# A change to a kernel

A Trainium2 kernel in raw Bass. Each change is traced through the code before it is run; then its result is given, and at the end why.

## The inputs

The reference program's inputs, by name, type and shape:

~~~text
x: float32 [8, 512, 512]
ctx_768: float32 [8, 512, 384]
L0_xattn_Wv: float32 [256, 512]
L0_xattn_bv: float32 [256]
L0_xattn_Wt: float32 [256, 384]
L0_xattn_bt: float32 [256]
L0_ffn_w1: float32 [2048, 512]
L0_ffn_conv_w: float32 [2048, 1, 3]
L0_ffn_conv_b: float32 [2048]
L0_ffn_w2: float32 [512, 2048]
L1_xattn_w_q: float32 [512, 512]
L1_xattn_b_q: float32 [512]
L1_xattn_w_k: float32 [384, 512]
L1_xattn_b_k: float32 [512]
L1_xattn_w_v: float32 [384, 512]
L1_xattn_b_v: float32 [512]
L1_xattn_w_o: float32 [512, 512]
L1_xattn_b_o: float32 [512]
L1_ffn_W_r: float32 [512, 512]
L1_ffn_W_k: float32 [512, 512]
L1_ffn_W_v: float32 [512, 512]
L1_ffn_mu_r: float32 [512]
L1_ffn_mu_k: float32 [512]
~~~

## The kernel

This version passes the check below. Parts that the changes do not touch are left out, as marked.

~~~python
from contextlib import ExitStack
import numpy as np
import concourse.bass as bass
from concourse import mybir
F32 = mybir.dt.float32
F16 = mybir.dt.float16
BF16 = mybir.dt.bfloat16
ALU = mybir.AluOpType
ACT = mybir.ActivationFunctionType
AX = mybir.AxisListType
P = 128
B, S, D = 8, 512, 512
DC, H0, F = 384, 256, 2048
NH, DH = 16, 32
TT = S // P
KD, KC, KH, KF = D // P, DC // P, H0 // P, F // P
# ... lines 17 to 28 left out
    def wait(self, eng, b, k):
        n = self.count(b, k)
        if isinstance(n, int) and n <= 1 + self.base:
            return
        eng.wait_ge(self.sem, n)
        if not isinstance(n, int) and eng.engine in (mybir.EngineType.Pool, mybir.EngineType.DVE, mybir.EngineType.SP):
            eng.nop(nofuse=True)
def starts():
    each = lambda names, value: {n: value for n in names.split()}
# ... lines 38 to 50 left out
def program(nc, x_d, ctx_d, wv_d, bv_d, wt_d, bt_d, w1_d, cw_d, cb_d, w2_d,
            wq_d, bq_d, wk_d, bk_d, wvv_d, bvv_d, wo_d, bo_d, wr_d, wkk_d, wvo_d, mur_d, muk_d, out_d):
    with ExitStack() as ctx:
# ... lines 54 to 77 left out
        with ExitStack() as ffn:
# ... lines 79 to 81 left out
            env.update(w1q=raw[0][:, 0:KD * F // 2].bitcast(F16), cb=fm("cb", [P, KF]), cwm=fm("cwm", [P, 3 * KF]),
# ... lines 83 to 99 left out
def norm_tools(env, a, sem, tally, load=None, parts=False):
# ... lines 101 to 130 left out
    def chunk(e, b, c, bank, src=None):
        for q in range(TT):
            last = e.transpose(bank[:, q * P:(q + 1) * P], (src or z)[:, q, c * P:(c + 1) * P], env["ident"][:, :])
        last.then_inc(s_T.sem, 1)
    def tensor(e, b, T, free, ready=None, src=None):
        (ready or s_z).wait(e, b, TT)
        for c in range(KD):
            free.wait(e, b, max(c - 1, 0))
            chunk(e, b, c, T[c % 2], src)
    if parts:
        return stats, moments, normalise, pool, chunk, tensor, s_T, s_z, s_rstd
# ... lines 142 to 161 left out
def cosine_attention(env, x_d, ctx_d, wv_d, bv_d, wt_d, bt_d, raw, w1_d, w2_d, cw_d, cb_d):
    nc, X, tile, banks, ident, ones = (env[k] for k in ("nc", "X", "tile", "banks", "ident", "ones"))
    with ExitStack() as ctx:
# ... lines 165 to 179 left out
        cw = sb("cw", [P, 3 * KF])
# ... lines 181 to 192 left out
        s_zh, s_zl = tally("zh", KD), tally("zl", KD)
# ... lines 194 to 201 left out
        stats, moments, normalise, ln_p, chunk, ln_t, s_T, s_z, s_rstd = norm_tools(env, a, sem, tally, s_x, parts=True)
# ... lines 203 to 233 left out
        def _(e):
# ... lines 235 to 245 left out
            def split(b, i):
# ... lines 247 to 263 left out
            def step(b, last):
                split(b, 0)
                split(b, 1)
# ... lines 267 to 269 left out
                split(b, 2)
                split(b, 3)
# ... lines 272 to 278 left out
        def _(e):
            def high(b, c):
                s_proj.wait(e, b, 0)
                s_T.wait(e, b, c + 1)
                e.activation(zh[:, c, :], T[c][:, :], ACT.Copy).then_inc(s_zh.sem, 1)
# ... lines 284 to 321 left out
            for c in range(KD):
                high(0, c)
# ... lines 324 to 340 left out
            def step(b, last):
# ... lines 342 to 352 left out
                if not last:
# ... lines 354 to 357 left out
                    for c in range(KD):
                        high(b + 1, c)
# ... lines 360 to 364 left out
        def _(e):
            def low(b, c):
                s_zh.wait(e, b, c + 1)
                e.tensor_tensor(zl[:, c, :], T[c][:, :], zh[:, c, :], ALU.subtract).then_inc(s_zl.sem, 1)
# ... lines 369 to 404 left out
            def low_f(c):
                s_zh.wait(e, B, c + 1)
                e.tensor_tensor(zl[:, c, :], T[c][:, :], zh[:, c, :], ALU.subtract).then_inc(s_zl.sem, 1)
# ... lines 408 to 432 left out
            for c in range(KD):
                low(0, c)
            def step(b, last):
# ... lines 436 to 460 left out
                for c in range(KD):
                    if not last:
                        low(b + 1, c)
# ... lines 464 to 474 left out
        def _(e):
            e.wait_ge(s_const, 4)
            def project(b, i):
# ... lines 478 to 481 left out
                if i == KH:
                    s_zl.wait(e, b, KD)
# ... lines 484 to 527 left out
                    last = e.matmul(DB[q][:, :], pl[:, m, rows], ph[:, KH + m, :], start=False, stop=(m == KH - 1))
                last.then_inc(s_dot.sem, 1)
            def total(i):
                e.wait_ge(s_ws, sum(PARTS) + 2 if i else PARTS[0] + 1)
                s_root.wait(e, B - 1 if i else 2, 2)
                e.matmul(NV[:, 8 + i:9 + i], ones[:, :], totals[:, i:i + 1], start=True, stop=True).then_inc(s_wp, 1)
            def transposed(b, c, prev=None):
                if c == 0:
                    if b == B:
                        s_r2.wait(e, 0, TT)
                    else:
                        s_z.wait(e, b, TT)
                if prev is not None and c < 2:
                    s_zl.wait(e, prev, c + 1)
                if prev is not None and c >= 2:
                    s_y.wait(e, prev, c - 1)
                (f_chunk if b == B else chunk)(e, 0 if b == B else b, c, T[c])
            for c in range(KD):
                transposed(0, c)
            e.wait_ge(s_lo, 1)
            def step(b, last):
                for i in range(2 * KH):
                    project(b, i)
                    if b == 3 and i == 0:
                        total(0)
                norms_t(b)
                dots_high(b, 0)
                dots_high(b, 1)
                norms_v(b, (0, 1))
                norms_v(b, (2, 3))
                dots_high(b, 2)
                dots_high(b, 3)
                for q in range(TT):
                    dots_low(b, q)
                if last:
                    total(1)
                for c in range(KD):
                    transposed(b + 1, c, b)
            steps(e, step)
def ternary_ffn(env, raw, w2_d, ctx_d, wq_d, wk_d):
    nc, X, banks, ident, ones = (env[k] for k in ("nc", "X", "banks", "ident", "ones"))
    tile = lambda b, q: env["tile"](0 if isinstance(b, int) and b == B else b, q)
    with ExitStack() as ctx:
        sb = lambda n, shape, dt=F32: ctx.enter_context(nc.sbuf_tensor("f_" + n, shape, dt))
        sem = lambda n: env["sems"]["f"][n]
        tally = lambda n, per, by=1: Tally(sem(n), per, by)
        z, mv, rstd = (env["f"][k] for k in ("z", "mv", "rstd"))
        am, s1, rs1, s_am, s_r1, s_r2 = (env[k] for k in ("am", "s1", "rs1", "f_am", "f_r1", "f_r2"))
        w1q, cb, cwm, wm, wr, nround, round_c = (env[k] for k in ("w1q", "cb", "cwm", "wm", "wr", "nround", "round_c"))
        w2q = sb("w2q", [P, KF * D], F16)
        w1raw, w2raw = raw
        NG, NQ = 8, 8
        pairs = w1raw[:, KD * F // 2:].rearrange("p (j s i) -> p j s i", s=S, i=2)
        gq = w2raw[:, 0:NQ * S].rearrange("p (j s) -> p j s", s=S)
        whole16 = w2raw[:, 0:NQ * S].bitcast(F16).rearrange("p (j s t) -> p j s t", s=S, t=2)
        others = w2raw[:, NQ * S:].rearrange("p (j s i) -> p j s i", s=S, i=2)
        zz, wq, wkv, cf, ch = (env[k] for k in ("zz", "wq", "wkv", "cf", "ch"))
        zh = lambda odd, c: (zz, wq)[odd][:, c * S:(c + 1) * S]
        zl = lambda odd, c: (zz, wq)[odd][:, (KD + c) * S:(KD + c + 1) * S]
        raw_q = w1q[:, 0:2 * KD * D].bitcast(F32)
        raw_k = w1q[:, 2 * KD * D:2 * (KD + KC) * D].bitcast(F32)
        next_h = (wq[:, 0:KD * D], wkv[:, 0:KC * D])
        next_l = (wq[:, KD * D:2 * KD * D], wkv[:, KC * D:2 * KC * D])
        nmr = sb("nmr", [P, TT])
        am2, q2, s2, rs2 = sb("am2", [P, TT]), sb("q2", [P, TT]), sb("s2", [P, TT]), sb("rs2", [P, 2, TT])
        slot32 = lambda x, k: env[x][:, 2 * k * S:2 * (k + 1) * S].bitcast(F32)
# ... lines 594 to 601 stand in the diff
        GROUPS = ((0, NG), (NG, 14), (14, KF))
        SHIFT = 1536.0
        RAISE = ROUND + 0x6600
        y = [slot32("wkv", 4), slot32("wkv", 5), slot32("cx", 0), slot32("cx", 1)]
        t = env["cx"][:, 2 * KC * S:4 * KC * S].bitcast(F32).rearrange("p (n s) -> p n s", s=S)
        shift = sb("shift", [P, 1])
        ident16, nshift, w2sum = sb("ident16", [P, P], F16), sb("nshift", [P, P], F16), sb("w2sum", [P, D], F16)
        HB, AB, OB = banks[0:3], banks[3], banks[4:8]
        NHB = len(HB)
        s_wd, s_ws, s_wt, s_wq, s_c = (sem(n) for n in ("wd", "ws", "wt", "wq", "c"))
        s_zh, s_zl = tally("zh", KD), tally("zl", KD)
        s_h, s_y, s_c1, s_g = (tally(n, KF) for n in ("h", "y", "c1", "g"))
        s_t, s_c3, s_pk = tally("t", NSPLIT), tally("c3", NSPLIT), tally("pk", 2 * len(GROUPS) - 1)
        s_c2 = tally("c2", len(DIRECT))
        s_aT, s_am2, s_rs2, s_bc, s_s2b = (tally(n, k) for n, k in
                                                 (("aT", 1), ("am2", 3), ("rs2", 1), ("bc", 1), ("s2b", 1)))
        s_u, s_gq = tally("u", KF), tally("gq", KF - len(BY_ACT))
        s_nmr, s_ga = tally("nmr", 2), tally("ga", len(BY_ACT))
        s_l2, s_res = tally("l2", KF + TT - 1), tally("res", TT)
        s_tm = sem("tm")
        stats, moments, normalise, ln_p, chunk, ln_t, s_T, s_z, s_rstd = env["f_norm"]
        def g(odd, j):
            return (others if odd and j < NG else pairs)[:, j // 2, :, j % 2]
        nsplit = lambda j: sum(i not in DIRECT for i in range(j))
        ndirect = lambda j: sum(i in DIRECT for i in range(j))
        on_act = lambda r: r in BY_ACT
# ... lines 628 to 634 stand in the diff
        def rounded(e, b, r):
            if on_act(r):
                s_ga.wait(e, b, nact(r + 1))
            else:
                s_gq.wait(e, b, r + 1 - nact(r + 1))
        def slot(e, b, r):
            if r < NQ:
                s_l2.wait(e, b - 1, r + NQ + 1 if r + NQ + 1 < KF else s_l2.per)
            else:
                s_l2.wait(e, b, r - NQ + 1)
        def steps(e, step, unrolled=False):
            step(0, 0, False, False, True, True)
            step(1, 1, True, False, True, True)
            if unrolled:
                for b in range(2, B - 2):
                    step(b, b % 2, True, True, True, True)
            else:
                with e.Fori(1, B // 2 - 1) as pair:
                    step(pair * 2, 0, True, True, True, True)
                    step(pair * 2 + 1, 1, True, True, True, True)
            step(B - 2, 0, True, True, True, True)
            step(B - 1, 1, True, True, False, False, True)
        block = ctx.enter_context(nc.Block())
        @block.sync
        def _(e):
            credit(e, env, "s")
            credit(e, env, "m")
            s_h.wait(e, B - 1, KF)
            for r, d in ((raw_q, wq_d), (raw_k, wk_d)):
                e.dma_start(r.rearrange("p (c n) -> p c n", n=D), d.rearrange("(c p) n -> p c n", p=P)).then_inc(s_wd, 16)
            e.wait_ge(s_wd, 32)
            s_g.wait(e, B - 1, KF)
            s_pk.wait(e, B - 1, s_pk.per)
            e.dma_start(cf, ctx_d[0:DC, :].rearrange("(c p) s -> p c s", p=P)).then_inc(s_wd, 16)
        @block.gpsimd
        def _(e):
            e.memset(shift[:, :], RAISE).then_inc(s_c, 1)
            e.memset(nshift[:, :], -SHIFT).then_inc(s_c, 1)
            def scaled(b, odd, r):
                if r == 0:
                    s_s2b.wait(e, b, 1)
                o = g(odd, ORDER[r])
                e.tensor_tensor(o, o, s2b[:, :], ALU.mult).then_inc(s_u.sem, 1)
            def tap(b, odd, j):
                s_t.wait(e, b, nsplit(j + 1))
                s_c1.wait(e, b, j + 1)
                o = y[j % NY][:, 0:S - 1]
                e.tensor_tensor(o, o, t[:, (nsplit(j) + odd) % NTP, 0:S - 1], ALU.add).then_inc(s_c3.sem, 1)
            def centre(b):
                s_rstd.wait(e, b, 1)
                e.tensor_tensor(nmr[:, :], mv[:, :, 0], rstd[:, :], ALU.mult).then_inc(s_nmr.sem, 1)
                s_nmr.wait(e, b, 1)
                e.tensor_scalar(nmr[:, :], nmr[:, :], -1.0, None, ALU.mult).then_inc(s_nmr.sem, 1)
            def step(b, odd, has_a, has_c, ahead, ahead2, extra=False):
                for j in range(KF):
                    if has_c:
                        for r in in_step(lambda r: SCALED[r] - KF, j):
                            scaled(b - 2, odd, r)
                    if has_a:
                        for r in in_step(lambda r: SCALED[r], j):
                            scaled(b - 1, 1 - odd, r)
                    if ahead2 and j == 9:
                        ln_p(e, b + 2)
                        centre(b + 2)
                    if j not in DIRECT:
                        tap(b, odd, j)
# ... lines 701 to 707 stand in the diff
            def high(b, odd, c, bank):
                s_h.wait(e, b - 1, 0)
                s_T.wait(e, b, c + 1)
                e.activation(zh(odd, c), bank[:, :], ACT.Copy).then_inc(s_zh.sem, 1)
            def middle(b, odd, j):
                s_g.wait(e, b, j - NY + 1)
                s_h.wait(e, b, j + 1)
                e.activation(y[j % NY], hb(odd, j), ACT.Identity, bias=cb[:, j:j + 1],
                             scale=cwm[:, 3 * j + 1:3 * j + 2]).then_inc(s_y.sem, 1)
            def late(b, odd, j):
                p = nsplit(j)
                s_c3.wait(e, b, p + 1 - NTP if odd or p >= NTP else min(p - 1, 0))
                e.activation(t[:, (p + odd) % NTP, 0:S - 1], hb(odd, j)[:, 1:S], ACT.Copy,
                             scale=cwm[:, 3 * j + 2:3 * j + 3]).then_inc(s_t.sem, 1)
            def silu(b, odd, j, reused):
                if j in DIRECT:
                    s_c1.wait(e, b, j + 1)
                else:
                    s_c3.wait(e, b, nsplit(j + 1))
                if reused:
                    if j < NG:
                        rounded(e, b - 2, NG + j)
                    else:
                        rounded(e, b - 1, j - NG)
                e.activation(g(odd, j), y[j % NY], ACT.Silu).then_inc(s_g.sem, 1)
            def whole(b, odd, r):
                slot(e, b, r)
                s_u.wait(e, b, r + 1)
                e.activation(gq[:, r % NQ, :], g(odd, ORDER[r]), ACT.Copy, bias=RAISE).then_inc(s_ga.sem, 1)
            def rescaled(b, q):
                s_am.wait(e, b, 3)
                e.activation(z[:, q, :], z[:, q, :], ACT.Copy, scale=s1[:, q:q + 1], bias=ROUND)\
                    .then_inc(s_r1.sem, 1)
            def normalised(b, q):
                s_nmr.wait(e, b, 2)
                s_T.wait(e, b, 0)
                e.activation(z[:, q, :], tile(b, q), ACT.Identity, bias=nmr[:, q:q + 1], scale=rstd[:, q:q + 1])\
                    .then_inc(s_z.sem, 1)
            def spread_out(b):
                s_u.wait(e, b, 0)
                s_bc.wait(e, b, 1)
                e.activation(s2b[:, :], AB[:, :], ACT.Copy).then_inc(s_s2b.sem, 1)
            def settled(i):
                e.wait_ge(s_wt, 2 * (i + 1))
                last = e.activation(w2q[:, i * F:(i + 1) * F], w2raw[:, i * F:(i + 1) * F], ACT.Copy, bias=-ROUND)
                if i == KD - 1:
                    last.then_inc(s_wq, 1)
            def step(b, odd, has_a, has_c, ahead, ahead2, extra=False):
                for j in range(KF):
                    mine = []
                    if has_c:
                        mine += [(b - 2, odd, r) for r in in_step(lambda r: act_step(r) - KF, j) if on_act(r)]
                    if has_a:
                        mine += [(b - 1, 1 - odd, r) for r in in_step(act_step, j) if on_act(r)]
                    middle(b, odd, j)
                    if j not in DIRECT:
                        late(b, odd, j)
                    for m in mine:
                        whole(*m)
                    if j >= 2:
                        silu(b, odd, j - 2, has_c if j - 2 < NG else has_a)
                    elif has_a:
                        silu(b - 1, 1 - odd, KF - 2 + j, has_c)
                    if has_a and j == 7:
                        spread_out(b - 1)
                    if not has_a and j < TT:
                        normalised(1, j)
                    if not has_a and j in (4, 6, 8, 10):
                        settled(j // 2 - 2)
                    if has_a and not has_c and j == 1:
                        e.wait_ge(s_ws, 1)
                        e.activation(w2sum[:, :], AB[:, :], ACT.Copy).then_inc(s_wq, 1)
                    if ahead2 and j >= 12:
                        normalised(b + 2, j - 12)
                    late_by = 0 if has_a else 2
                    if ahead and j - late_by in (4, 5):
# ... lines 784 to 797 stand in the diff
            for n, r in enumerate((raw_q, raw_k)):
                e.activation(next_h[n], r, ACT.Copy, scale=WS).then_inc(s_wq, 1)
            spread_out(B - 1)
            for r in range(KF):
                e.wait_ge(s_tm, r + 1)
                slot(e, B - 1, r)
                e.activation(gq[:, r % NQ, :], g(1, ORDER[r]), ACT.Copy, bias=RAISE).then_inc(s_ga.sem, 1)
            e.wait_ge(s_wd, 48)
            s_c3.wait(e, B - 1, NSPLIT)
            e.activation(ch, cf, ACT.Copy).then_inc(s_wq, 1)
        @block.vector
        def _(e):
            def ratio(i):
                piece = w2raw[:, i * F:(i + 1) * F]
                e.tensor_scalar(piece, piece, wr[:, 1:2], 1.0, ALU.mult, ALU.min).then_inc(s_wt, 1)
            def ternary(i):
                piece = w2raw[:, i * F:(i + 1) * F]
                e.wait_ge(s_wt, 2 * i + 1)
                e.tensor_scalar(piece, piece, -1.0, ROUND, ALU.max, ALU.add).then_inc(s_wt, 1)
            def token_scales(b):
                s_z.wait(e, b, TT)
                e.tensor_reduce(am[:, :], z[:, :, :], AX.X, ALU.max, apply_absolute_value=True).then_inc(s_am.sem, 1)
                s_am.wait(e, b, 1)
                e.tensor_scalar(rs1[:, :], am[:, :], 1e-5, 1.0 / 127.0, ALU.max, ALU.mult).then_inc(s_am.sem, 1)
                s_am.wait(e, b, 2)
                e.reciprocal(s1[:, :], rs1[:, :]).then_inc(s_am.sem, 1)
            def rescale(b, q):
                s_r1.wait(e, b, q + 1)
                e.tensor_scalar(z[:, q, :], z[:, q, :], ROUND, rs1[:, q:q + 1], ALU.subtract, ALU.mult)\
                    .then_inc(s_r2.sem, 1)
            def low(b, odd, c, bank):
                s_zh.wait(e, b, c + 1)
                e.tensor_tensor(zl(odd, c), bank[:, :], zh(odd, c), ALU.subtract).then_inc(s_zl.sem, 1)
            def whole(b, odd, r):
                slot(e, b, r)
                s_u.wait(e, b, r + 1)
                e.tensor_scalar(gq[:, r % NQ, :], g(odd, ORDER[r]), RAISE, None, ALU.add).then_inc(s_gq.sem, 1)
            def taps(b, odd, j):
                s_y.wait(e, b, j + 1)
                h, o = hb(odd, j), y[j % NY]
                if j in DIRECT:
                    e.scalar_tensor_tensor(o[:, 0:S - 1], h[:, 1:S], cwm[:, 3 * j + 2:3 * j + 3], o[:, 0:S - 1],
                                           ALU.mult, ALU.add).then_inc(s_c2.sem, 1)
                    s_c2.wait(e, b, ndirect(j + 1))
                else:
                    s_t.wait(e, b, nsplit(j + 1))
                e.scalar_tensor_tensor(o[:, 1:S], h[:, 0:S - 1], cwm[:, 3 * j:3 * j + 1], o[:, 1:S],
                                       ALU.mult, ALU.add).then_inc(s_c1.sem, 1)
            def largest(b, odd, k):
                lo, hi = GROUPS[k]
                s_g.wait(e, b, hi)
                if k == 0:
                    s_aT.wait(e, b, 0)
                    s_pk.wait(e, b, 0)
                elif k > 1:
                    s_pk.wait(e, b, 2 * k - 1)
                src = others if odd and k == 0 else pairs
                e.tensor_reduce(part[:, :] if k else top[:, :], src[:, lo // 2:hi // 2, :, :].rearrange("p j s i -> p s j i"),
                                AX.XY, ALU.max, apply_absolute_value=True).then_inc(s_pk.sem, 1)
                if k:
                    s_pk.wait(e, b, 2 * k)
                    e.tensor_tensor(top[:, :], top[:, :], part[:, :], ALU.max).then_inc(s_pk.sem, 1)
            def scales(b):
                s_aT.wait(e, b, 1)
                e.tensor_reduce(am2[:, :], AB[:, :].rearrange("p (q n) -> p q n", n=P), AX.X, ALU.max)\
                    .then_inc(s_am2.sem, 1)
                s_am2.wait(e, b, 1)
                e.tensor_scalar(q2[:, :], am2[:, :], 1e-5, 1.0 / 127.0, ALU.max, ALU.mult).then_inc(s_am2.sem, 1)
                s_am2.wait(e, b, 2)
                s_bc.wait(e, b, 0)
                e.reciprocal(s2[:, :], q2[:, :]).then_inc(s_am2.sem, 1)
            def residual(b, odd, q):
                s_rs2.wait(e, b, 1)
                s_l2.wait(e, b, KF + q)
                e.scalar_tensor_tensor(tile(b, q), OB[q][:, :], rs2[:, odd, q:q + 1], tile(b, q),
                                       ALU.mult, ALU.add).then_inc(s_res.sem, 1)
            def back(b, odd):
                s_am2.wait(e, b, 2)
                s_res.wait(e, b - 1, 0)
                e.tensor_scalar(rs2[:, odd, :], q2[:, :], wm[:, 1:2], None, ALU.mult)\
                    .then_inc(s_rs2.sem, 1)
            def step(b, odd, has_a, has_c, ahead, ahead2, extra=False):
                for j in range(KF):
                    taps(b, odd, j)
                    if has_c:
                        for r in in_step(lambda r: dve_step(r) - KF, j):
                            if not on_act(r):
                                whole(b - 2, odd, r)
                    if has_a:
                        for r in in_step(dve_step, j):
                            if not on_act(r):
                                whole(b - 1, 1 - odd, r)
                    if not has_a and j < 2 * KD:
                        (ternary if j % 2 else ratio)(j // 2)
                    if ahead and j == (0 if has_a else 3):
                        token_scales(b + 1)
                    if has_a and j == 1:
                        largest(b - 1, 1 - odd, 2)
                    if has_a and j == 3:
                        scales(b - 1)
                        back(b - 1, 1 - odd)
                    late_by = 0 if has_a else 2
                    if ahead and j - late_by in (4, 5):
                        rescale(b + 1, 2 * (j - late_by - 4))
# ... lines 902 to 913 stand in the diff
                        for q in in_step(lambda q: (4, 5, 6, 6)[q] if q < TT else -1, j):
                            stats(e, b + 2, q)
                        if j == 7:
                            moments(e, b + 2)
            for q in range(TT):
                stats(e, 1, q)
# ... lines 920 to 925 stand in the diff
            back(B - 1, 1)
            for q in range(TT):
                residual(B - 2, 0, q)
            e.wait_ge(s_s2b.sem, s_s2b.count(B - 1, 1))
            for r in range(KF):
                o = g(1, ORDER[r])
                e.tensor_tensor(o, o, s2b[:, :], ALU.mult).then_inc(s_tm, 1)
            s_T.wait(e, B, KD)
            for n, r in enumerate((raw_q, raw_k)):
                e.wait_ge(s_wq, 3 + n)
                e.scalar_tensor_tensor(next_l[n], r, WS, next_h[n], ALU.mult, ALU.subtract).then_inc(s_tm, 1)
            for q in range(TT):
                residual(B - 1, 1, q)
        @block.tensor
        def _(e):
            def linear1(b, odd, j):
                if j == 0:
                    s_zl.wait(e, b, KD)
                s_c1.wait(e, b, j + 1 - NHB if odd or j >= NHB else min(j - 1, 0))
                for c in range(KD):
                    cols = slice(c * F + j * P, c * F + (j + 1) * P)
                    e.matmul(hb(odd, j), w1q[:, cols], zh(odd, c), start=(c == 0), stop=False)
                    last = e.matmul(hb(odd, j), w1q[:, cols], zl(odd, c), start=False, stop=(c == KD - 1))
                last.then_inc(s_h.sem, 1)
            def maxima(b):
                s_pk.wait(e, b, s_pk.per)
                for q in range(TT):
                    last = e.transpose(AB[:, q * P:(q + 1) * P], top[:, q * P:(q + 1) * P], ident[:, :])
                last.then_inc(s_aT.sem, 1)
            def spread(b):
                s_am2.wait(e, b, 3)
                for q in range(TT):
                    last = e.matmul(AB[:, q * P:(q + 1) * P], s2[:, q:q + 1].to_broadcast([P, P]), ident[:, :],
                                    start=True, stop=True)
                last.then_inc(s_bc.sem, 1)
            def unshift():
                for q in range(TT):
                    e.matmul(OB[q][:, :], nshift[:, :], w2sum[:, :], start=True, stop=False)
            def products(r):
                for q in range(TT):
                    last = e.matmul(OB[q][:, :], whole16[:, r % NQ, q * P:(q + 1) * P, 0], w2q[:, ORDER[r] * D:(ORDER[r] + 1) * D],
# ... lines 967 to 999 stand in the diff
                        last.then_inc(s_ws, 1)
                    if has_a and j == 4:
                        if not has_c:
                            e.wait_ge(s_wq, 2)
                        maxima(b - 1)
# ... lines 1005 to 1014 stand in the diff
                linear2(B - 2, r)
            spread(B - 1)
            s_res.wait(e, B - 1, 0)
            unshift()
            for r in range(KF):
                e.wait_ge(s_ga.sem, s_ga.count(B - 1, r + 1))
                products(r)
def softmax_attention(env, ctx_d, bq_d, bk_d, wv_d, bv_d, wo_d, bo_d, wr_d, wkk_d, mur_d, muk_d):
    nc, X, tile, banks, pairs, ident, ones = (env[k] for k in ("nc", "X", "tile", "banks", "pairs", "ident", "ones"))
    UNITS = 4 * TT
    NSH = 12
    Q_AT = ((-1, -1, 1, 3), (-1, -1, 1, 3), (0, 1, 2, 3), (0, 1, 2, 3))
    K_AT = ((3, 5, 7), (5, 7, 7), (7, 7.5, 11), (3, 3.5, 5))
    V_AT = ({2: (7, 7.5, 9, 11), 3: (11.5, 11.5, 13, 15)}, {}, {}, {0: (7, 7, 9, 11), 1: (11, 11.5, 13, 15)})
    T_AT = (8, 11, 11.5, 14)
    O_AT = ({}, {3: ((0, 0),), 7.5: ((0, 1),), 9: ((0, 2),), 11: ((0, 3),), 12: ((1, 0),), 13: ((1, 1),), 15: ((1, 2),)},
            {-1: ((1, 3),), 3: ((2, 0),), 5: ((2, 1),), 7: ((2, 2),), 9: ((2, 3),), 11: ((3, 0),), 11.5: ((3, 1),), 13: ((3, 2),)},
            {-1: ((3, 3),)})
    RES_AT = ({}, {12: 0}, {0: 1, 9: 2}, {0: 3})
    STATS_AT, MOMENTS_AT, NORM_AT = {0: (0, 1, 2), 4: (3,)}, 4, (0, 1, 2, 3)
    DN_TILE, AN_AT = (1, 1, 1, 2), 12
    RC_AT = ({4: (0,), 8: (1,)}, {4: (0,), 10: (1,)}, {4: (0,), 10: (1,)}, {8: (0,), 12: (1,)})
    MIX_UNITS, XF_UNITS = (2, 4, 8, 10, 13), (3, 5, 9, 11)
    SLOT = (0, 4, 8, 4)
    END_BANK, END_UNITS = (6, 7, 2, 3), (8, 10, 12, 14)
    with ExitStack() as ctx:
        sb = lambda n, shape, dt=F32: ctx.enter_context(nc.sbuf_tensor("s_" + n, shape, dt))
        sem = lambda n: env["sems"]["s"][n]
        tally = lambda n, per, by=1: Tally(sem(n), per, by)
        z = sb("z", [P, TT, D])
        a = dict(st=sb("st", [P, TT, 6]), mv=sb("mv", [P, TT, 2]), ve=sb("ve", [P, TT]), rstd=sb("rstd", [P, TT]),
                 z=z)
        zz, cx, wq, wkv, mu, omu = (env[k] for k in ("zz", "cx", "wq", "wkv", "mu", "omu"))
        rows_of, zh, zl, cf, ch, cl = (env[k] for k in ("rows_of", "zh", "zl", "cf", "ch", "cl"))
        qkh = (rows_of(cx, 4 * KC, 4 * KC + 2), sb("qkh", [P, 2, S], F16))
        qkl = rows_of(cx, 4 * KC + 2, 4 * KC + 4)
        part_w = lambda x, k, i: x[:, i * k * D:(i + 1) * k * D]
        wh = dict(q=part_w(wq, KD, 0), k=part_w(wkv, KC, 0), v=part_w(wkv, KC, 2), o=sb("woh", [P, KD * D], F16)[:, :])
        wl = dict(q=part_w(wq, KD, 1), k=part_w(wkv, KC, 1), v=part_w(wkv, KC, 3), o=sb("wol", [P, KD * D], F16)[:, :])
        bq, bk, bv, bo = sb("bq", [P, NG]), sb("bk", [P, NG]), sb("bv", [P, NG]), sb("bo", [P, D])
        qkf = sb("qkf", [P, S])
        QA, KA = sb("QA", [P, NG, 4, S], F16), sb("KA", [P, NG, 4, S], F16)
        V = sb("V", [P, NG, TT, 4 * DH])
        mx, mrow = sb("mx", [P, 4, TT]), sb("mrow", [4 * TT, P], F16)
        E = sb("E", [P, 12, S])
        AT = sb("AT", [P, 2, S])
        ath, atl = sb("ath", [P, NG, S], F16), sb("atl", [P, NG, S], F16)
        zf = zz[:, :].bitcast(F32).rearrange("p (c s) -> p c s", s=S + 1)
        xh, xl = rows_of(cx, 0, 2 * KD), rows_of(cx, 2 * KD, 4 * KD)
        flat = lambda x: x.rearrange("p m h s -> p (m h s)").bitcast(F32)
        raw_k, raw_r = flat(QA[:, 0:2, :, :]), flat(QA[:, 2:4, :, :])
        part = [flat(KA[:, 0:1, :, :])[:, k * S:(k + 1) * S] for k in range(2)]
        xf = [flat(KA[:, 1:2, :, :])[:, k * S:(k + 1) * S] for k in range(2)] + [qkf[:, :]]
        HALF = KD * D // 2
        mixed_h = [(wq[:, 0:KD * D], wq[:, KD * D:]), (wkv[:, 0:KD * D], wkv[:, KD * D:2 * KD * D])]
        MX, MAXED, NUM, DEN, R6, R7 = banks[0:4], pairs[0:2], banks[4], banks[5], banks[6], banks[7]
        s_bank = lambda u, nxt: MX[u % (4 if nxt else 2)]
        q_bank = lambda m: 6 if m in (1, 2) else 7
        v_bank = lambda m: 7 if m == 1 else 6
        s_hi, s_lo, s_b, s_c = (sem(n) for n in ("hi", "lo", "b", "c"))
        s_raw = [sem(f"raw{i}") for i in range(4)]
        s_cf = tally("cf", 1, 16)
        s_zh, s_zl, s_ch, s_cl = tally("zh", KD), tally("zl", KD), tally("ch", KC), tally("cl", 1)
        s_p, s_qkf, s_qkh, s_qkl = (tally(n, 2 * NG) for n in ("p", "qkf", "qkh", "qkl"))
        s_vp, s_V = tally("vp", NG), tally("V", NG)
# ... lines 1080 to 1088 left out
        s_o, s_res, s_bo = tally("o", TT), tally("res", TT), tally("bo", TT)
# ... lines 1090 to 1092 left out
        stats, moments, normalise, ln_p, chunk, ln_t, s_T, s_z, s_rstd = norm_tools(norm_env, a, sem, tally, parts=True)
# ... lines 1094 to 1097 left out
        def group(b, m, ahead):
            return (b, m + ahead) if m + ahead < NG else (b + 1, m + ahead - NG)
# ... lines 1100 to 1115 left out
        def stack(e, b, m, w, which=range(12)):
# ... lines 1117 to 1121 left out
            high = qkh[m % 2]
            parts = ((high, high, qkl), (high, qkl, high))[w]
# ... lines 1124 to 1173 left out
        def _(e):
# ... lines 1175 to 1177 left out
            def low(b, m, w, f=qkf[:, :]):
                s_sh[(m - 1) % NG][w].wait(e, b, NSH if m else 0)
                s_qkh.wait(e, b, 2 * m + w + 1)
                e.tensor_tensor(qkl[:, w, :], f, qkh[m % 2][:, w, :], ALU.subtract).then_inc(s_qkl.sem, 1)
# ... lines 1182 to 1196 left out
            def step(b, m, first, last):
# ... lines 1198 to 1208 left out
                if proj:
                    low(*proj, 0)
# ... lines 1211 to 1215 left out
                if proj:
                    low(*proj, 1)
# ... lines 1218 to 1235 left out
            low(0, 0, 0)
            low(0, 0, 1, AT[:, 0, :])
# ... lines 1238 to 1240 left out
            low(0, 1, 0)
            low(0, 1, 1)
# ... lines 1243 to 1255 left out
        def _(e):
            def high(b, c, bank):
                s_p.wait(e, b, -1)
                s_T.wait(e, b, c + 1)
                e.activation(zh[:, c, :], bank[:, :], ACT.Copy).then_inc(s_zh.sem, 1)
# ... lines 1261 to 1326 left out
            def step(b, m, first, last):
# ... lines 1328 to 1347 left out
                elif div:
# ... lines 1349 to 1351 left out
                for u in range(UNITS):
# ... lines 1353 to 1357 left out
                    for c in range(KD):
                        if m == 1 and u <= T_AT[c] < u + 1:
                            if last:
                                shifted(c)
                            else:
                                high(b + 1, c, R7)
                    if last and m == 3 and u in MIX_UNITS:
                        mix(MIX_UNITS.index(u))
# ... lines 1366 to 1405 left out
        def _(e):
            def low(b, c, bank):
                s_zh.wait(e, b, c + 1)
                e.tensor_tensor(zl[:, c, :], bank[:, :], zh[:, c, :], ALU.subtract)\
                    .then_inc(s_zl.sem, 1)
# ... lines 1411 to 1422 left out
            def residual(b, q, bank=R6):
                s_bo.wait(e, b, q + 1)
                s_o.wait(e, b, q + 1)
                e.scalar_tensor_tensor(tile(b, q), bank[:, :], 1 / WS, tile(b, q), ALU.mult, ALU.add)\
                    .then_inc(s_res.sem, 1)
# ... lines 1428 to 1434 left out
            def step(b, m, first, last):
                proj, nxt, div, late = what(b, m, first, last)
                if last and m == 0:
                    s_res.wait(e, 1, 0)
                for u in range(UNITS):
                    if first and m == 0 and u == 5:
                        wvec(e, (1,))
                    if last and m == 3:
# ... lines 1443 to 1449 left out
                        if u in XF_UNITS:
                            mix(XF_UNITS.index(u))
                    if u in RES_AT[m] and not first:
                        residual(b - 1, RES_AT[m][u])
                    if nxt and u % 4 == 0:
                        maxima(*nxt, u // 4)
                    for c in range(KD):
                        if m == 1 and not last and u - 1 < T_AT[c] <= u:
                            low(b + 1, c, R7)
# ... lines 1459 to 1468 left out
                    if m == 1 and u in NORM_AT:
                        normalise(e, b + 1, (NORM_AT.index(u),))
# ... lines 1471 to 1479 left out
            high, low_r, raw_0 = mixed_h[1][0][:, :HALF], mixed_h[1][1][:, :HALF], raw_r[:, :HALF]
            e.tensor_scalar(high, raw_0, WS, None, ALU.mult).then_inc(s_lo, 1)
            e.wait_ge(s_lo, 5)
            e.scalar_tensor_tensor(low_r, raw_0, WS, high, ALU.mult, ALU.subtract).then_inc(s_lo, 1)
# ... lines 1484 to 1489 left out
            for q in range(TT):
                residual(B - 1, q, banks[END_BANK[q]])
# ... lines 1492 to 1495 left out
        def _(e):
# ... lines 1497 to 1504 left out
            def queries(b, m, w, c, bank=None):
                bank = bank or (7 if w else q_bank(m))
                n, k, xh, xl = (("q", KD, zh, zl), ("k", KC, ch, cl))[w]
                if c == 0:
                    if m == 0:
                        (s_zl, s_cl)[w].wait(e, b, (KD, 1)[w])
# ... lines 1511 to 1529 left out
            def maxima(b, m, q):
# ... lines 1531 to 1534 left out
                high = qkh[m % 2]
                for h in range(4):
                    head = slice(h * DH, (h + 1) * DH)
                    last = e.matmul(MX[h][:, :], high[head, 0, q * P:(q + 1) * P], high[head, 1, :], start=True, stop=True)
# ... lines 1539 to 1569 left out
            def transposed(b, c, end=False):
                if c == 0:
                    s_z.wait(e, b, TT)
                take(7)
                chunk(e, b, c, R7)
                reader[7] = (s_zh if end else s_zl, b, c + 1)
            def output(b, q, c, i=6, end=False):
                if end:
                    e.wait_ge(s_al.sem, s_al.count(b, c + 1) + (q if c == NG - 1 else 0))
                elif q == 0:
                    s_al.wait(e, b, c + 1)
                if c == 0:
# ... lines 1582 to 1586 left out
                    reader[i] = (s_res, b, q + 1)
# ... lines 1588 to 1592 left out
            def step(b, m, first, last):
# ... lines 1594 to 1596 left out
                def between(u):
                    if m == 1 and u in T_AT:
                        transposed(b + 1, T_AT.index(u), last)
# ... lines 1600 to 1613 left out
                    if last and m == NG - 1 and u in END_UNITS:
                        q = END_UNITS.index(u)
# ... lines 1616 to 1680 left out
            high, low = mixed_h[0]
            for c in range(KD):
                cols = slice(c * D, c * D + P)
                last = product(banks[0][:, :], lambda c: high[:, cols], lambda c: low[:, cols], lambda c: xh[:, c, :],
                               lambda c: xl[:, c, :], c, KD)
            last.then_inc(s_first_key, 1)
def channel_mix(env, wvo_d, out_d):
    nc, X, tile, banks, ident = (env[k] for k in ("nc", "X", "tile", "banks", "ident"))
    with ExitStack() as ctx:
# ... lines 1690 to 1729 left out
            def transposed(b):
                for q in range(TT):
                    cols = slice(q * P, (q + 1) * P)
                    s_zth.wait(e, b, q + 1)
                    e.dma_start_transpose(zTh[:, :, cols], zth[:, q, :]).then_inc(s_zT[q].sem, 16)
                    s_ztl.wait(e, b, q + 1)
                    e.dma_start_transpose(zTl[:, :, cols], ztl[:, q, :]).then_inc(s_zT[q].sem, 16)
# ... lines 1737 to 1782 left out
        def _(e):
            def high(b, q):
                s_z.wait(e, b, q + 1)
                e.activation(zth[:, q, :], z[:, q, :], ACT.Copy).then_inc(s_zth.sem, 1)
# ... lines 1787 to 1800 left out
            def keys(b, first=False):
                s_vp.wait(e, b, 0)
                for m in range(KD):
# ... lines 1804 to 1813 left out
                    if first and m < 2:
                        high(b + 1, 2 * m)
                        high(b + 1, 2 * m + 1)
# ... lines 1817 to 1820 left out
            def step(b, last, first=False):
                if not first and not last:
                    for q in range(TT):
                        high(b + 1, q)
# ... lines 1825 to 1838 left out
        def _(e):
# ... lines 1840 to 1849 left out
            def low(b, q):
                s_zth.wait(e, b, q + 1)
                e.tensor_tensor(ztl[:, q, :], z[:, q, :], zth[:, q, :], ALU.subtract).then_inc(s_ztl.sem, 1)
# ... lines 1853 to 1865 left out
            def step(b, nxt, after, first=False):
                if nxt:
                    for q in range(TT):
# ... lines 1869 to 1871 left out
                        low(b + 1, q)
# ... lines 1873 to 1937 left out
def kernel(**inputs):
# ... lines 1939 to 1945 left out
    laid = [
# ... lines 1947 to 1951 left out
        ("cw", g["L0_ffn_conv_w"].reshape(KF, P, 3).transpose(1, 0, 2).reshape(P, 3 * KF)),
# ... lines 1953 to 1971 left out
~~~

## The check

Each version is built for the chip and then run in the instruction-level simulator with its race detector on. The run must end, and the outputs must be finite and agree with the reference within bounds. A version can fail by a data race, a semaphore race, a deadlock, NaN or inf, wrong values, a read of memory that it has not written, or a refusal by the build. The simulator fills memory that was never written with NaN and refuses most reads of bytes that still belong to an earlier tile. The race detector takes semaphore waits and drains, with what follows from them, as order. Queue order serves between TensorE's matmuls and transposes, except in the row-tile case below; on another engine it does not order a compute instruction's write after an earlier compute instruction's read, whatever the distance. It also counts as data races, when nothing orders them, two engines on one PSUM bank and 32-partition quadrant, reads included; two matmuls from different row tiles of one tiling mode into one bank and quadrant; and two Pool instructions in which different Q7 cores both read or both write the same 16 partitions, the cores being counted from each operand's start partition. A wait on an engine's compute instruction covers its earlier compute instructions. Most reads of SBUF or PSUM bytes last written under another tensor's name are refused, padding included.

## Change 1, to the kernel above

~~~diff
--- before.py
+++ after.py
@@ -594,8 +594,9 @@
         part, top, s2b = slot32("cx", 2), slot32("cx", 6), slot32("cx", 7)
         NY, NTP = 4, 3
         ORDER = tuple(range(NG, KF)) + tuple(range(NG))
-        SCALED = (7, 8, 8, 9, 10, 10, 11, 12, 13, 14, 15, 15, 16, 17, 18, 19)
-        SECOND = (15, 16, 16, 17, 18, 18, 19, 20, 20, 21, 21, 22, 23, 23, 24, 25)
+        SCALED = (7, 8, 8, 9, 10, 10, 11, 12, 14, 15, 16, 17, 18, 19, 20, 21)
+        SECOND = (16, 17, 18, 19, 20, 21, 22, 22, 23, 24, 24, 25, 26, 27, 28, 29)
+        TURN_AT = (8, 9, 11, 12)
         DIRECT = (2, 3, 7, 9, 13, 14)
         NSPLIT = KF - len(DIRECT)
         BY_ACT = (0, 1, 2, 4, 5, 6, 7, 8, 10, 11, 12, 14)
@@ -628,7 +629,6 @@
         nact = lambda r: sum(i < r for i in BY_ACT)
         hb = lambda odd, j: HB[(j + odd) % NHB][:, :]
         first_bank = lambda c: banks[3 - c % 2]
-        zbank = lambda c: OB[c - 1] if c else AB
         in_step = lambda when, j: [r for r in range(KF) if when(r) == j]
         dve_step = lambda r: SCALED[r] + 1
         act_step = lambda r: SCALED[r] + 2
@@ -701,7 +701,7 @@
             ln_p(e, 1)
             centre(1)
             steps(e, step)
-            for r in (12, 13, 14, 15):
+            for r in range(10, KF):
                 scaled(B - 2, 0, r)
         @block.scalar
         def _(e):
@@ -784,14 +784,14 @@
                         rescaled(b + 1, 2 * (j - late_by - 4))
                         rescaled(b + 1, 2 * (j - late_by - 4) + 1)
                     if ahead or extra:
-                        for c in in_step(lambda c: (10, 11, 11, 12)[c] if c < KD else -1, j):
-                            high(b + 1, 1 - odd, c, zbank(c))
+                        if j in TURN_AT:
+                            high(b + 1, 1 - odd, TURN_AT.index(j), AB)
             e.wait_ge(s_c, 2)
             e.activation(ident16[:, :], ident[:, :], ACT.Copy).then_inc(s_c, 1)
             steps(e, step)
             silu(B - 1, 1, KF - 2, True)
             silu(B - 1, 1, KF - 1, True)
-            for r in (10, 11, 12, 14):
+            for r in (8, 10, 11, 12, 14):
                 whole(B - 2, 0, r)
             e.wait_ge(s_wd, 32)
             s_T.wait(e, B, KD)
@@ -902,12 +902,12 @@
                         rescale(b + 1, 2 * (j - late_by - 4) + 1)
                     if j in (10, 15):
                         largest(b, odd, (10, 15).index(j))
-                    if has_c and j in (8, 9):
-                        residual(b - 2, odd, 2 * (j - 8))
-                        residual(b - 2, odd, 2 * (j - 8) + 1)
                     if ahead or extra:
-                        for c in in_step(lambda c: (11, 11, 12, 12)[c] if c < KD else -1, j):
-                            low(b + 1, 1 - odd, c, zbank(c))
+                        if j in TURN_AT:
+                            low(b + 1, 1 - odd, TURN_AT.index(j), AB)
+                    if has_c and j == 14:
+                        for q in range(TT):
+                            residual(b - 2, odd, q)
                     if ahead2 and isinstance(b, int) and b == B - 2 and j == 0:
                         s_res.wait(e, 1, 0)
                     if ahead2:
@@ -920,6 +920,7 @@
             moments(e, 1)
             steps(e, step, unrolled=True)
             largest(B - 1, 1, 2)
+            whole(B - 2, 0, 9)
             whole(B - 2, 0, 13)
             whole(B - 2, 0, 15)
             scales(B - 1)
@@ -967,33 +968,28 @@
                                     start=False, stop=(r == KF - 1))
                     if r == KF - 1 or q == TT - 1:
                         last.then_inc(s_l2.sem, 1)
-            def linear2(b, r, split=False):
+            def linear2(b, r):
                 if r == 0:
                     s_res.wait(e, b, 0)
-                    if split:
-                        s_zl.wait(e, b + 2, KD)
                     unshift()
                 rounded(e, b, r)
                 products(r)
-            def transposed(b, c, has_c, extra):
+            def transposed(b, c, extra):
                 if c == 0:
                     (s_z if extra else s_r2).wait(e, b, TT)
                     s_s2b.wait(e, b - 1, 0)
-                elif has_c:
-                    s_res.wait(e, b - 3, c)
-                chunk(e, b, c, zbank(c))
+                else:
+                    s_zl.wait(e, b, c)
+                chunk(e, b, c, AB)
             def step(b, odd, has_a, has_c, ahead, ahead2, extra=False):
                 for j in range(KF):
                     linear1(b, odd, j)
                     if has_c:
                         for r in in_step(lambda r: SECOND[r] - KF, j):
                             linear2(b - 2, r)
-                    if has_a:
-                        for r in in_step(lambda r: SECOND[r], j):
-                            linear2(b - 1, r, ahead or extra)
                     if not has_a and j == 15:
                         e.wait_ge(s_wq, 1)
-                        s_zl.wait(e, b + 1, 1)
+                        s_zl.wait(e, b + 1, KD)
                         for i in range(KF):
                             last = e.matmul(AB[:, :], ident16[:, :], w2q[:, i * D:(i + 1) * D],
                                             start=(i == 0), stop=(i == KF - 1))
@@ -1005,10 +1001,10 @@
                     if has_a and j == 7:
                         spread(b - 1)
                     if ahead or extra:
-                        for c in in_step(lambda c: (10, 11, 12, 12)[c] if c < KD else -1, j):
-                            transposed(b + 1, c, has_c, extra)
+                        if j in TURN_AT:
+                            transposed(b + 1, TURN_AT.index(j), extra)
             steps(e, step)
-            for r in range(1, 13):
+            for r in range(13):
                 linear2(B - 2, r)
             maxima(B - 1)
             for r in range(13, KF):
~~~

### Trace

1. Hunks in order.
 - SCALED is later from r=8; SECOND is at least 16 throughout; TURN_AT=(8,9,11,12) is new.
 - zbank is removed.
 - Pool tail now scales block B-2 for r=10..15.
 - ACT: `high` takes AB (bank 3) at TURN_AT; the tail adds whole 8.
 - DVE: `low` takes AB at TURN_AT; the four residuals of b-2 move from j=8,9 to j=14; the tail adds whole 9.
 - PE: linear2 loses `split` and its `s_zl.wait(e, b + 2, KD)`; transposed drops the s_res wait and waits s_zl(b,c); the has_a linear2 loop goes; the w2sum wait becomes KD; the tail starts at r=0.
 - No new tile or shape; touched are gq slots, g, s2b, rs2, AB, OB, s_l2, s_u, s_ga, s_gq, s_zl and s_res.

2. Coverage of each r. In step b, linear2(b-2,r) runs at j = 0,1,2,3,4,5,6,6,7,8,8,9,10,11,12,13: sixteen calls under has_c. Step B-1 finishes block B-3, and the tail `for r in range(13)` plus 13..15 does B-2; `products` does B-1.
 - Pool: SCALED<16 gives r=0..9 in step b+1, and 10..15 follow at j=0..5 of step b+2. The tail starts at 10.
 - ACT's act_step for 8,10,11,12,14 is 16,18,19,20,22; its tail lists those five.
 - DVE's dve_step: r=3 at 10; 9,13,15 at 16,20,22; its tail has 9, 13, 15. Nothing is doubled or lost, and each queue keeps s_u, s_ga and s_gq in block order.

3. Can the eight gq slots deadlock now that products run later? `slot` for r>=8 waits s_l2(b,r-7).
 - Whole 8 (ACT j=0) needs product 0, PE j=0. Whole 9 (DVE j=0) needs product 1, PE j=1; linear1(b,1) asks only c1(b,0) or less, so PE gets there.
 - Whole 10 (ACT 2) needs product 2 (PE 2). Whole 11 (ACT 3) needs product 3 (PE 3), behind c1(b,1), from DVE taps(0), which precede whole 9.
 - Whole 12 (ACT 4) needs product 4, issued before maxima. Whole 13 (DVE 4) needs product 5, behind c1(b,3). Whole 14 (ACT 6) and 15 (DVE 6) need products 6 and 7 at PE 6, behind c1(b,4), taps(3).
 - DVE j=3 `scales` waits for PE maxima at j=4; that needs c1(b,2), largest at DVE j=1 and silu(b-1,15) at ACT j=1. All are earlier.

4. Slots for r<8 of b-1 wait for products 8..15 of b-2.
 - ACT 9: whole 0, product 8 at PE 7. ACT 10: 1 and 2, products 9 and 10 at PE 8. DVE 10: 3, product 11 at PE 9. ACT 12: 4 and 5, products 12 and 13 at PE 10 and 11. ACT 13: 6, PE 12. ACT 14: 7, which waits for s_l2.per, PE 13.
 - PE 13 itself needs c1(b,11), taps(10). No ring.

5. Is g overwritten before rounding? silu(b,1) at ACT 3 waits rounded(b-2,9), DVE 0. silu(b,5) at ACT 7 waits r=13, DVE 4. silu(b,7) at ACT 9 waits r=15, DVE 6. silu(b,8) at ACT 10 waits rounded(b-1,0), ACT 9; silu(b,11) at ACT 13 waits r=3, DVE 10. Each wait is in `silu` and its source is earlier. Scaled 13, 14, 15 come from Pool j=3,4,5, before the wholes at 4, 6, 6.

6. s2b: `spread_out` at ACT 7 has `s_u.wait(e, b, 0)` with b-1, so all scaling of b-2 is done; Pool's last is j=5, and the new block starts at j=7.

7. AB with four turns. PE 8: c=0 waits s_r2 and s_s2b(b,0), so spread_out(b-1) has read AB. PE 9: c=1 waits zl 1, from DVE low(0) at j=8. PE 11: c=2 waits zl 2, DVE 9. PE 12: c=3 waits zl 3, DVE 11. `low` waits s_zh, so the ACT read has ended too, and ACT and DVE do not read the bank together.
 - ACT 12 runs normalised(b+2,0) before high(3); it waits for all four s_T of b+1. The fourth needs only low(2), hence high(2) at ACT 11, so high(3) is not in the loop.

8. Next writer of AB: linear1(b+1,0) waits s_zl(b+1,KD), before maxima at j=4. In step 0 the w2sum matmuls at j=15 would overrun low(3) with the old count 1; `s_zl.wait(e, b + 1, KD)` covers them. ACT's copy of w2sum is covered by s_wq 2 before the first maxima. In step 0 the rescales run at j=6,7, before the turn at 8.

9. Last block: turning B ends in AB at step B-1, and the removed split wait formerly gave s_zl(B,KD). Does the tail's maxima(B-1) overwrite AB unread? It waits `s_pk.wait(e, b, s_pk.per)`; the last of those increments comes from largest(B-1,1,2), after low(B,3) on DVE. A wait on an engine's compute instruction covers its earlier compute instructions, and low(B,3) waited for high(B,3). That orders both reads.

10. OB is now used only for linear2. unshift for b-2 waits s_res(b-2,0), all residuals of b-3, issued at DVE 14 of step b-1. Those wait s_l2 up to 19, reached at PE 13, so DVE 14 does not stall on something later. For b-2=0 the wait is vacuous, but no reader of OB remains in this phase, and by step 2 PE has passed many DVE and ACT counts that come after the previous phase. w2sum was waited for in step 1 at j=4.
 - has_written: `start=True` of each unshift clears its own OB bank only; AB transposes no longer share these banks with a group.

11. rs2: back(b-1) at j=3 writes half 1-odd while residual(b-2) at j=14 reads half odd. The earlier reader of 1-odd is residual(b-3), covered by `s_res.wait(e, b - 1, 0)`. The tail is the same: back(B-1,1) waits s_res(B-2,0), residuals of B-3. At b=B-2, tile(0) is reused for stats(B); residual(0) ended in step 2, and s_res(1,0) is waited.

12. Tail rings: PE products 0..7 of B-2 use finished slots; ACT whole 8 waits product 0 after two silus needing rounded 6 and 7. DVE whole 9 waits product 1, 13 waits product 5, 15 waits product 7. Product 9 needs whole 9, which is before scales; maxima follows product 12 and needs largest, issued earlier. Then scales, spread and residuals proceed.

13. Names: zbank has no use left in the printed ternary_ffn lines; `split` and `has_c` arguments are gone at all callers. Operands keep their dtypes and memories, so no new legality question arises.

14. Weighing: no fault found. The riskiest access is maxima(B-1) writing AB after the turn of block B; the s_pk wait closes it. Next is the single-bank turn, closed by `s_zl.wait(e, b, c)`. The forecast is that the version passes.

Verdict before the run: it passes the check (chance of passing: 90 in 100).

### Result

The version passed the check. It also gave the right result on a Trainium2 chip.

## Why change 1 passed

A near version deadlocked:

~~~text
DeadlockException: Deadlock detected!
simulate(): machine quiescent with 37 timeline(s) still parked — deadlock:
  core 0 I-2364: parked on SemWait { wait: SyncWait { sync_type: semaphore, id: 150, ant_name: Some("f_h"), wait_mode: sem_ge_imm, wait_value: Some(129), wait_reg: None }, receive_overhead_ns: 0 }
  core 0 I-2420: parked on SemWait { wait: SyncWait { sync_type: semaphore, id: 154, ant_name: Some("f_t"), wait_mode: sem_ge_imm, wait_value: Some(11), wait_reg: None }, receive_overhead_ns: 8 }
[cut]
~~~

From that version to this one:

~~~diff
--- before.py
+++ after.py
@@ -597,5 +597,5 @@
         SCALED = (7, 8, 8, 9, 10, 10, 11, 12, 14, 15, 16, 17, 18, 19, 20, 21)
         SECOND = (16, 17, 18, 19, 20, 21, 22, 22, 23, 24, 24, 25, 26, 27, 28, 29)
-        TURN_AT = (8, 10, 12, 14)
+        TURN_AT = (8, 9, 11, 12)
         DIRECT = (2, 3, 7, 9, 13, 14)
         NSPLIT = KF - len(DIRECT)
~~~

The tight place is the four turns of the next block through the single bank `AB`. On ScalarE, `normalised(b + 2, j - 12)` starts at j=12, stands before `high`, and its `s_T.wait(e, b, 0)` asks for all four transposes of block b+1. The fourth transpose asks `s_zl.wait(e, b, c)` with c=3, so it needs `low` 2 and `high` 2. With `TURN_AT = (8, 9, 11, 12)` that `high` is issued at j=11, before the wait.

The near version's `TURN_AT = (8, 10, 12, 14)` puts `high` 2 at j=12, behind `normalised`. ScalarE then waits for a transpose that waits for an instruction behind ScalarE's own wait. In step 0, `late` for j=12 is already issued, which makes nine `f_t` increments (split j 0, 1, 4, 5, 6, 8, 10, 11, 12). The tenth belongs to j=15. The message's `f_t` wait for 11 fits `s_t.wait(e, b, nsplit(j + 1))` at j=15, likely Pool's `tap`. The `f_h` wait for 129 fits the sync engine's `s_h.wait(e, B - 1, KF)`, a bystander. The printed part of the message names no ScalarE wait. The rule comes from the code: a queue cannot pass a wait whose signal depends on a later instruction of that queue.

The trace in hindsight. The forecast was right. Step 7 decided it: it saw that `normalised(b+2,0)` waits for all four transposes and that the fourth "needs only low(2), hence high(2) at ACT 11". That is the ring the near version closes. The slot, `s_u` and `rounded` counts of steps 2 to 6 recount correctly. Step 14 named `maxima(B-1)` as the riskiest access; that was an open doubt, closed by the `s_pk` wait, and the pass settles it for the simulator. The separate chip run gave the right result. Step 13's remark on `zbank` covers printed lines only; the passing build fits it.

To carry over. When transposes are spread out through one bank, place each engine's reads of that bank against any wait on the same queue that asks for the whole set of transposes, including the order within one loop trip.
